# A change to a kernel

A Trainium2 kernel in raw Bass. Each change is traced through the code before it is run; then its result is given, and at the end why.

## The inputs

The reference program's inputs, by name, type and shape:

~~~text
x: float32 [3125, 256]
src: int32 [100000]
dst: int32 [100000]
edge_attr_64: float32 [100000, 64]
edge_weight: float32 [100000]
L0_gnn_W1: float32 [256, 256]
L0_gnn_att_src1: float32 [4, 64]
L0_gnn_att_dst1: float32 [4, 64]
L0_gnn_b1: float32 [256]
L0_gnn_W2: float32 [256, 256]
L0_gnn_att_src2: float32 [4, 64]
L0_gnn_att_dst2: float32 [4, 64]
L0_gnn_b2: float32 [256]
L1_gnn_Wq: float32 [256, 256]
L1_gnn_bq: float32 [256]
L1_gnn_Wk: float32 [256, 256]
L1_gnn_bk: float32 [256]
L1_gnn_Wv: float32 [256, 256]
L1_gnn_bv: float32 [256]
L2_gnn_W: float32 [320, 256]
L2_gnn_b: float32 [256]
L2_gnn_gamma: float32 [256]
L2_gnn_beta: float32 [256]
L3_gnn_W: float32 [4, 256, 64]
L3_gnn_a_self: float32 [4, 64]
L3_gnn_a_neigh: float32 [4, 64]
L3_gnn_bias: float32 [4, 64]
~~~

## The kernel

This version passes the check below. Parts that the changes do not touch are left out, as marked.

~~~python
from contextlib import ExitStack
import concourse.bass as bass
from concourse import mybir
P = 128
ALU = mybir.AluOpType
ACT = mybir.ActivationFunctionType
F32 = mybir.dt.float32
BF16 = mybir.dt.bfloat16
I32 = mybir.dt.int32
U32 = mybir.dt.uint32
AX = mybir.AxisListType
ENG = mybir.EngineType
N, D, E, DE = 3125, 256, 100000, 64
# ... lines 14 to 16 left out
STEP = 16
HALF = 8
QUAD = 4
T = -(-(E // P + 1) // STEP) * STEP
EP = T * P
U = -(-(T + NB - 1) // STEP) * STEP
# ... lines 23 to 25 left out
TURNS = U // STEP
PADNODE = NP - 1
ACCW = D + 8
TABW = D + 4
MASKW = 3 * P + 1
BUFS = 3
# ... lines 32 to 37 left out
        self.sem, self.n = sem, 0
    def up(self, instruction, by=1):
# ... lines 40 to 44 left out
def gnn_kernel(nc, x_in, src_in, dst_in, attr_in, ew_in, W1, as1, ad1, b1, W2, as2, ad2, b2, Wq, bq, Wk, bk, Wv, bv,
               L2W, L2b, L2g, L2be, L3W, L3as, L3an, L3b, out, upto=99, dumps=None):
    ctx = ExitStack()
    def sb(name, shape, dt=F32, c=ctx):
        return c.enter_context(nc.sbuf_tensor(name, shape, dt))
# ... lines 50 to 54 left out
    class Phase:
# ... lines 56 to 58 left out
        def sem(self, name):
            s = nc.alloc_semaphore(f"{name}_{taken[0]}")
            self.sems.append(s)
            return s
        def end(self):
            nc.clear_and_free_semaphores(self.sems)
            nc.all_engine_barrier()
    def copy(eng, to, of):
        return eng.tensor_scalar(to, of, 1.0, None, ALU.mult)
# ... lines 68 to 73 left out
    earlier = sb("earlier", [P, P])
# ... lines 75 to 100 left out
        ph = Phase()
# ... lines 102 to 157 left out
        ph = Phase()
# ... lines 159 to 180 left out
    def sort_by_source():
        with ExitStack() as c:
# ... lines 183 to 190 left out
            rows, made, turned, copied, saved = (ph.sem(n) for n in ("srt_rows", "srt_made", "srt_turned", "srt_copied", "srt_saved"))
            with ExitStack() as c2:
# ... lines 193 to 199 left out
                with nc.Block() as block:
                    @block.sync
                    def _(eng):
                        eng.dma_start(rec[:, :, :, :].rearrange("p c e f -> p c (e f)"),
                                      order["d"]["recs"].rearrange("(c p e) f -> p c (e f)", p=TR, e=P))\
                            .then_inc(rows, 16)
# ... lines 206 to 212 left out
                    def _(eng):
                        st = Steps(made)
                        eng.wait_ge(rows, 16)
# ... lines 216 to 241 left out
            with ExitStack() as c2:
# ... lines 243 to 249 left out
                with nc.Block() as block:
                    @block.vector
                    def _(eng):
                        eng.memset(zero[:, :], 0.0).then_inc(hot, 2)
                        with eng.Fori(0, T // STEP) as i:
                            for h in range(2):
                                hs, ts = slice(h * HALF, (h + 1) * HALF), bass.ds(i * STEP + h * HALF, HALF)
                                eng.wait_ge(summed, i * STEP + HALF * (h + 1))
# ... lines 258 to 271 left out
                    def _(eng):
                        eng.sem_inc(summed, STEP)
                        eng.wait_ge(hot, 2)
                        eng.matmul(hist[:, :], zero[:, :], zero[:, 0:NB], start=True, stop=False, skip_group_check=True)
                        with eng.Fori(0, T // STEP) as i:
                            for k in range(STEP):
                                if k % HALF == 0:
                                    eng.wait_ge(hot, i * 4 + 2 * (k // HALF) + 4)
# ... lines 280 to 293 left out
            with ExitStack() as c2:
# ... lines 295 to 310 left out
                with nc.Block() as block:
                    @block.sync
                    def _(eng):
                        with eng.Fori(0, TT) as i:
                            for h in range(2):
                                eng.wait_ge(hot, i * LOOPV + (LOOPV // 2) * (h + 1))
                                for rowbuf, rows_d in ((krow, keyrow_f), (lrow, lorow_f)):
                                    eng.dma_start(
                                        rowbuf[:, h, :],
                                        rows_d[bass.ds(i * STEP + h * HALF, HALF), :].rearrange("(o t) e -> o (t e)", o=1)
                                        .to_broadcast([P, HALF * P])).then_inc(rowin[h], 16)
                    @block.vector
                    def _(eng):
                        eng.sem_inc(hot, LOOPV)
                        with eng.Fori(0, TT) as i:
# ... lines 326 to 331 left out
                            for h in range(2):
                                eng.wait_ge(rowin[h], i * 32 + 32)
                                own(eng.tensor_scalar(lot[:, h, :], lrow[:, h, :], iota_col[:, :], None, ALU.is_equal))
                                for k in range(h * HALF, (h + 1) * HALF + 1):
# ... lines 336 to 343 left out
                                    if k > h * HALF:
                                        eng.wait_ge(picked, i * STEP + k)
                                        own(eng.scalar_tensor_tensor(
                                            out=junk2[:, (k - 1) % HALF, :], in0=got[:, (k - 1) % 2, 0:NB], scalar=1.0,
                                            in1=ohh[:, k - 1, :], op0=ALU.mult, op1=ALU.mult,
                                            accum_out=before[:, k - 1:k]), wait=(k == (h + 1) * HALF))
# ... lines 350 to 369 left out
                    def _(eng):
                        with eng.Fori(0, TT) as i:
                            for k in range(STEP):
                                eng.wait_ge(count_done, i * STEP + k + 1)
                                eng.activation(base[:, k % 2, :], hist[:, :], ACT.Copy).then_inc(base_ready, 1)
                    @block.gpsimd
                    def _(eng):
                        eng.sem_inc(sent, 2)
                        def scatter(i, h):
                            eng.wait_ge(hot, i * LOOPV + (LOOPV + (LOOPV // 2) * (h + 1)))
                            eng.sem_inc(seen, 1)
# ... lines 381 to 385 left out
                        def release(i, h):
                            for k in range(h * HALF, (h + 1) * HALF):
                                eng.wait_ge(landed[k], i * 16 + 16)
                            eng.sem_inc(sent, 1)
# ... lines 390 to 399 left out
    def units(o):
        od = order[o]
        with ExitStack() as c:
# ... lines 403 to 439 left out
            with nc.Block() as block:
# ... lines 441 to 521 left out
                def _(eng):
# ... lines 523 to 533 left out
                    eng.wait_ge(chain, marks["rows"])
# ... lines 535 to 561 left out
                def _(eng):
# ... lines 563 to 567 left out
                    eng.wait_ge(chain, marks["rows"])
# ... lines 569 to 576 left out
    def dense(tag, given, norm, mats, w_ap=None, b_aps=(), scores=None, stores=(), gathered=None, counted=None):
        M = len(mats)
        with ExitStack() as c:
            W = sb(f"dn_w_{tag}", [P, 2, M * D], F32, c)
            B = sb(f"dn_b_{tag}", [P, max(1, len(b_aps)), D], F32, c)
            V = sb(f"dn_v_{tag}", [P, 2, D], F32, c)
# ... lines 583 to 595 left out
            with nc.Block() as block:
                @block.sync
                def _(eng):
                    for dst, src in w_ap:
                        eng.dma_start(dst(W), src).then_inc(wl, 16)
                    for j, b in enumerate(b_aps):
                        eng.dma_start(B[:, j, :], flat(b).to_broadcast([P, D])).then_inc(wl, 16)
# ... lines 603 to 622 left out
                def _(eng):
                    eng.wait_ge(wl, 16 * n_w)
                    with eng.Fori(0, NB) as i:
# ... lines 626 to 630 left out
                        eng.wait_ge(outed, i * per + M)
# ... lines 632 to 637 left out
                def _(eng):
# ... lines 639 to 653 left out
                    eng.sem_inc(outed, per - (len(counted) if counted else 0))
# ... lines 655 to 662 left out
                    def finish_block(i, more):
# ... lines 664 to 674 left out
                        for m, dest in enumerate(mats):
                            if counted and m in counted:
                                heads = counted[m]
                                own(eng.tensor_tensor(
                                    dest[:, bi, 0:D + heads].rearrange("p o (h f) -> p (o h) f", h=heads)[:, :, 0:D // heads],
                                    pM[:, m, 0:D].rearrange("p (h f) -> p h f", h=heads),
                                    B[:, m, :].rearrange("p (h f) -> p h f", h=heads), ALU.add), wait=False)
# ... lines 682 to 684 left out
                            else:
                                own(copy(eng, dest[:, bi, 0:D], pM[:, m:m + 1, 0:D]), wait=bool(scores))
                        if scores:
# ... lines 688 to 690 left out
                            for j in range(2):
                                to = node_a[:, bi, D:TABW] if j == gathered else score_own[:, bi, :]
# ... lines 693 to 700 left out
        ph = Phase()
# ... lines 702 to 724 left out
    class Turn:
# ... lines 726 to 728 left out
        def plus(self, d):
            return Turn(self.i, self.k + d, self.bufs)
    class Ops:
        def __init__(self, sem, names, lead):
            self.sem, self.names, self.lead = sem, names, lead
            self.place = {n: k + 1 for k, n in enumerate(names)}
            self.k, self.behind = 0, 0
        def at(self, name, turn):
            return (turn.n + self.lead) * len(self.names) + self.place[name]
        def skip(self, *names):
            for n in names:
                assert self.names[self.k] == n, (self.names[self.k], n)
                self.k = (self.k + 1) % len(self.names)
                self.behind += 1
        def did(self, name, instruction):
            assert self.names[self.k] == name, (self.names[self.k], name)
            instruction.then_inc(self.sem, 1 + self.behind)
            self.k, self.behind = (self.k + 1) % len(self.names), 0
    def attend(tag, o, table, kind):
        od = order[o]
        H, F = 4, D // 4
        own_max = kind == "self"
        KX = 2 if own_max else 1
        C = 4 * KX
        CW = F + KX
        W = H * CW
        R = H * STEP
# ... lines 756 to 761 left out
        under = ["end", "top", "under"] + (["firsts"] if own_max else []) + ["shrink"]
        V = (["rescale", "rows0"] + scored + ["rows1", "add0", "add1", "add2", "add3", "col1", "carried", "carry",
# ... lines 764 to 766 left out
        A = (["picked", "ext0", "away1", "hot1", "ext1", "away2", "hot2", "ext2", "far_r0", "hot_r0", "away3", "hot3", "ext3", "far_r1", "hot_r1", "exp", "alphas",
              "away0", "hot0", "parts", "own"] + (["selfs"] if own_max else []))
        M = ["scores", "mm0", "mm1", "mm2", "mm3", "trip1", "mm4", "mm5", "mm6", "mm7", "trip2", "mm8", "mm9", "mm10", "mm11",
             "trip3", "spread0", "trip4", "mm12", "mm13", "mm14", "mm15", "back_turned", "spread1", "joined"]
        with ExitStack() as c:
            ring = sb(f"at_ring_{tag}", [P, BUFS * STEP, TABW], F32, c)
# ... lines 773 to 784 left out
            fwd = sb(f"at_fwd_{tag}", [R, P], F32, c)
            full = sb(f"at_full_{tag}", [R, P], F32, c)
            bwd = sb(f"at_bwd_{tag}", [R, P], F32, c)
            top = sb(f"at_max_{tag}", [R, P], F32, c)
            begin = sb(f"at_begin_{tag}", [R, 1], F32, c)
            end = sb(f"at_end_{tag}", [R, 1], F32, c)
# ... lines 791 to 796 left out
            al = sb(f"at_al_{tag}", [P, KX, H, STEP], F32, c)
            factor = sb(f"at_factor_{tag}", [P, 1, H, 1], F32, c)
            hot = sb(f"at_hot_{tag}", [P, 2, QUAD, P], F32, c)
            rows = sb(f"at_rows_{tag}", [P, 2, QUAD, H, CW], F32, c)
# ... lines 801 to 811 left out
            vec, act, mat, fed, told = (ph.sem(n) for n in ("at_vector", "at_scalar", "at_tensor", "at_fed", "at_told"))
# ... lines 813 to 827 left out
            with nc.Block() as block:
                @block.sync
                def _(eng):
# ... lines 831 to 845 left out
                    def feed_rows(t, h):
                        eng.dma_start(rows_r[:, h, :], od["relrow"][bass.ds(t.n * STEP + h * HALF, HALF), :]
                                      .rearrange("(o t) e -> o (t e)", o=1).to_broadcast([P, HALF * P])).then_inc(rows_in[h], 16)
# ... lines 849 to 858 left out
                    def step(t, first):
                        if not first:
                            eng.wait_ge(vec, v.at("shrink", t.plus(-1)))
                        feed_masks(t.plus(2))
                        if not first:
                            eng.wait_ge(act, s.at("hot3", t.plus(-1)))
                        feed_nrel(t.plus(1))
                        eng.wait_ge(mat, m.at("scores", t))
# ... lines 867 to 878 left out
                def _(eng):
                    with eng.Fori(0, LAPS) as i:
                        for k in range(BUFS):
                            t = Turn(i, k)
                            eng.wait_ge(idx_in[t.slot], t.lap * 16 + 16)
                            for q in range(STEP // QUAD):
                                eng.wait_ge(vec, v.at(f"rows{q}", t.plus(-2)))
                                eng.sem_inc(fed, 1)
# ... lines 887 to 892 left out
                def _(eng):
# ... lines 894 to 898 left out
                    eng.memset(acc2[:, 0, :, :], 0.0).then_inc(vec, len(V) - 4)
                    eng.memset(acc2[:, 1, :, :], 0.0).then_inc(vec, len(V))
                    def step(t, sums, scores, spreads):
# ... lines 902 to 910 left out
                        def add(*us):
                            for u in us:
# ... lines 913 to 915 left out
                                eng.wait_ge(mat, m.at(f"mm{u}", t))
                                done("rescale" if u < 2 else f"add{u - 2}", t)
                                to = acc2[:, u % 2, bass.ds(gs[u], 1), 0:W]
                                v.did(f"add{u}", eng.tensor_tensor(to, to, po[:, u % 4:u % 4 + 1, 0:W], ALU.add))
                        def weigh_rows(q):
                            if not sums:
                                return v.skip(f"rows{q}")
                            us = slice(q * QUAD, (q + 1) * QUAD)
                            v.did(f"rows{q}", eng.tensor_tensor(
                                rows[:, q % 2, :, :, 0:F],
                                ring[:, a.slot * STEP + q * QUAD:a.slot * STEP + (q + 1) * QUAD, 0:D]
                                .rearrange("p u (h f) -> p u h f", h=H),
                                pe[:, 0:R].rearrange("p (h u) -> p h u", h=H)[:, :, us].rearrange("p h u -> p u h")
                                .rearrange("p u (h o) -> p u h o", o=1).to_broadcast([P, QUAD, H, F]), ALU.mult))
                        if sums:
                            done("factor", a)
                            to = acc2[:, :, bass.ds(gs[0], 1), 0:W].rearrange("p a o (h f) -> p (a o) h f", h=H)
# ... lines 933 to 938 left out
                        if scores:
                            eng.wait_ge(mat, m.at("scores", t))
# ... lines 941 to 955 left out
                            v.did("fwd", eng.tensor_tensor_scan(fwd[:, :], brk, tops_in, -BIG, ALU.add, ALU.max))
# ... lines 957 to 960 left out
                        if scores:
                            eng.wait_ge(mat, m.at("trip1", t))
# ... lines 963 to 974 left out
                        if scores:
                            eng.wait_ge(mat, m.at("trip2", t))
# ... lines 977 to 986 left out
                        if scores:
                            eng.wait_ge(mat, m.at("trip3", t))
# ... lines 989 to 995 left out
                        if scores:
                            eng.wait_ge(mat, m.at("trip4", t))
                            v.did("end", copy(eng, end[:, :], col4))
                            done("end", t)
                            v.did("top", eng.tensor_tensor_scan(top[:, ::-1], brk_after, full[:, ::-1], end[:, 0:1],
                                                                ALU.add, ALU.max))
                            done("top", t)
                            v.did("under", eng.tensor_tensor(
                                less[:, 0:EX].rearrange("r (k e) -> r k e", k=KX), logits[:, 1:1 + KX, :],
                                top[:, :].rearrange("r (o e) -> r o e", o=1).to_broadcast([R, KX, P]), ALU.subtract))
# ... lines 1006 to 1009 left out
                            v.did("shrink", eng.tensor_scalar(less[:, EX:EX + 1], begin[:, :], top[:, 0:1], 0.0,
                                                              ALU.subtract, ALU.min))
# ... lines 1012 to 1016 left out
                            v.did("factor", eng.tensor_scalar(
                                factor[:, :, :, :].rearrange("p a h o -> p (a h o)"), pe[:, KX * R:KX * R + H],
                                od["notfirst"][:, bass.ds(t.n, 1)], None, ALU.max))
# ... lines 1020 to 1023 left out
                    eng.tensor_tensor(acc2[:, 0, :, 0:W], acc2[:, 0, :, 0:W], acc2[:, 1, :, 0:W], ALU.add).then_inc(vec, 1)
                    eng.wait_ge(vec, v.at("add15", Turn(LAPS - 1, 3)) + 1)
                @block.tensor
                def _(eng):
                    def step(t, sums, scores, spreads):
                        a = t.plus(-1)
                        def reduce(q):
                            for j in range(QUAD):
# ... lines 1032 to 1035 left out
                                if j == 0:
                                    eng.wait_ge(vec, v.at(f"rows{q}", t))
# ... lines 1038 to 1042 left out
                        def trip(k, after, out, of, size):
# ... lines 1044 to 1046 left out
                            eng.sem_inc(told, 1)
# ... lines 1048 to 1061 left out
                        if scores:
# ... lines 1063 to 1065 left out
                            eng.sem_inc(told, 1)
# ... lines 1067 to 1083 left out
                        if scores:
                            eng.wait_ge(act, s.at("exp", t))
                            eng.sem_inc(told, 1)
# ... lines 1087 to 1104 left out
                def _(eng):
                    done = lambda name, t: eng.wait_ge(act, s.at(name, t))
                    def step(t, sums, scores, spreads):
                        a = t.plus(-1)
                        def one_hot(q, of, free):
                            if free is not None:
                                eng.wait_ge(mat, free)
# ... lines 1112 to 1119 left out
                        def extras(q, free):
                            eng.wait_ge(mat, free)
# ... lines 1122 to 1124 left out
                        if scores:
                            for q in range(STEP // QUAD):
                                eng.wait_ge(landed[t.slot][q], t.lap * 64 + 64)
                            if sums:
                                eng.wait_ge(mat, m.at("scores", a))
# ... lines 1130 to 1134 left out
                        def hot_rows(h):
# ... lines 1136 to 1138 left out
                            if scores:
                                eng.wait_ge(mat, m.at(f"spread{h}", a))
# ... lines 1141 to 1160 left out
                        if scores:
                            eng.wait_ge(vec, v.at("shrink", t))
                            s.did("exp", eng.activation(expd[:, :], less[:, :], ACT.Exp))
                            eng.wait_ge(mat, m.at("back_turned", t))
# ... lines 1165 to 1167 left out
                            one_hot(0, t, m.at("mm11", t) if sums else None)
                        else:
                            s.skip("exp", "alphas", "away0", "hot0")
                        if spreads:
                            eng.wait_ge(mat, m.at("spread1", t))
                            s.did("parts", eng.activation(parts[:, :, :, :],
                                                          pb[:, :, :, :].rearrange("p u k c -> p k c u"), ACT.Copy))
                            eng.wait_ge(mat, m.at("joined", t))
                            s.did("own", eng.activation(logits[:, 0, :], joined[0:R, :], ACT.Copy))
                            if own_max:
                                s.did("selfs", eng.activation(logits[:, 2, :], joined[R:2 * R, :], ACT.Copy))
# ... lines 1179 to 1181 left out
            ph.end()
    def attend_dot(tag, o, table, k_tab):
        od = order[o]
        H, F = 8, D // 8
        CW = F + 1
        W = H * CW
        R = H * STEP
        BUF = 2
# ... lines 1190 to 1198 stand in the diff
             "mm4", "mm5", "mm6", "mm7", "scores", "trip1", "mm8", "mm9", "trip2", "mm10", "mm11", "trip3", "mm12", "mm13",
             "trip4", "mm14", "mm15", "back_turned"]
        with ExitStack() as c:
            ring = sb(f"ad_ring_{tag}", [P, BUF * STEP, D + W], F32, c)
            idx = sb(f"ad_idx_{tag}", [P, BUF, STEP], U32, c)
            nrel = sb(f"ad_nrel_{tag}", [P, BUF, STEP], F32, c)
            masks = sb(f"ad_masks_{tag}", [R, BUF, P + 1], F32, c)
            totf = sb(f"ad_totf_{tag}", [1, BUF, H, STEP], F32, c)
            totb = sb(f"ad_totb_{tag}", [1, BUF, H, STEP], F32, c)
            tot_last = sb(f"ad_totl_{tag}", [1, BUF], F32, c)
            rows_r = sb(f"ad_rr_{tag}", [P, 2, HALF * P], BF16, c)
            hot_r = sb(f"ad_hr_{tag}", [P, 2, HALF * P], F32, c)
            prod = sb(f"ad_prod_{tag}", [P, QUAD, D], F32, c)
            dots = sb(f"ad_dots_{tag}", [P, H, STEP], F32, c)
            fwd = sb(f"ad_fwd_{tag}", [R, P], F32, c)
            full = sb(f"ad_full_{tag}", [R, P], F32, c)
            bwd = sb(f"ad_bwd_{tag}", [R, P], F32, c)
            top = sb(f"ad_max_{tag}", [R, P], F32, c)
            begin = sb(f"ad_begin_{tag}", [R, 1], F32, c)
            end = sb(f"ad_end_{tag}", [R, 1], F32, c)
            line_f = sb(f"ad_linef_{tag}", [1, H, STEP], F32, c)
            line_b = sb(f"ad_lineb_{tag}", [1, H, STEP], F32, c)
            run_f = sb(f"ad_runf_{tag}", [1, H, STEP], F32, c)
            run_b = sb(f"ad_runb_{tag}", [1, H, STEP], F32, c)
# ... lines 1223 to 1228 stand in the diff
            tt = ps(f"ad_tt_{tag}", [P, 512], c)
            pe = ps(f"ad_pe_{tag}", [P, R + H], c)
            logits = tt[:, 0:P]
            row1, row3 = tt[0:1, P:P + R], tt[0:1, 2 * P:2 * P + R]
            col2, col4 = tt[0:R, 2 * P + R:2 * P + R + 1], tt[0:R, 2 * P + R + 1:2 * P + R + 2]
# ... lines 1234 to 1246 stand in the diff
                step(turn(0, 0), False, True, True)
                with step.eng.Fori(0, EVEN) as i:
                    for k in range(1, BUF + 1):
                        step(turn(i, k), True, True, True)
                step(last(1), True, True, True)
                step(last(2), True, True, False)
                step(last(3), True, False, False)
            with nc.Block() as block:
                @block.sync
                def _(eng):
# ... lines 1257 to 1261 left out
                    def feed_masks(t):
# ... lines 1263 to 1265 left out
                        for w, to in ((0, totf[:, t.slot, :, 1:STEP]), (1, totb[:, t.slot, :, 0:STEP - 1])):
                            eng.dma_start(to, od["totals"][w:w + 1, bass.ds(t.n * STEP + w, STEP - 1)]
                                          .rearrange("w (o u) -> w o u", o=1).to_broadcast([1, H, STEP - 1]))\
# ... lines 1269 to 1271 left out
                    def feed_rows(t, h):
                        eng.dma_start(rows_r[:, h, :], od["relrow"][bass.ds(t.n * STEP + h * HALF, HALF), :]
                                      .rearrange("(o t) e -> o (t e)", o=1).to_broadcast([P, HALF * P])).then_inc(rows_in[h], 16)
# ... lines 1275 to 1280 left out
                    for h in range(2):
                        eng.wait_ge(act, s.at(f"hot_r{h}", turn(0, -1)))
                        feed_rows(turn(0, 1), h)
                    def step(t, first, more):
                        if not first:
                            eng.wait_ge(vec, v.at("shrink", t.plus(-1)))
                        feed_masks(t.plus(1))
                        if more:
                            eng.wait_ge(vec, v.at("dot3", t))
                            feed_idx(t.plus(2))
                            eng.wait_ge(act, s.at("hot_r0", t))
                            feed_rows(t.plus(2), 0)
                        if not first:
                            eng.wait_ge(act, s.at("hot3", t))
                        feed_nrel(t.plus(1))
                        if more:
                            eng.wait_ge(act, s.at("hot_r1", t))
                            feed_rows(t.plus(2), 1)
                    step(turn(0, 0), True, True)
                    with eng.Fori(0, EVEN) as i:
                        for k in range(1, BUF + 1):
                            step(turn(i, k), False, True)
# ... lines 1303 to 1309 stand in the diff
                            eng.sem_inc(fed, 1)
                            for u in range(q * QUAD, (q + 1) * QUAD):
                                eng.indirect_dma_start(
# ... lines 1313 to 1322 stand in the diff
                    eng.memset(totf[:, :, :, 0:1], -BIG).then_inc(vec, 1)
                    eng.memset(totb[:, :, :, STEP - 1:STEP], -BIG).then_inc(vec, 1)
                    eng.memset(line_f[:, :, 0:1], -BIG).then_inc(vec, 1)
                    eng.memset(line_b[:, :, STEP - 1:STEP], -BIG).then_inc(vec, 1)
                    eng.memset(acc2[:, 0, :, :], 0.0).then_inc(vec, 1)
                    eng.memset(acc2[:, 1, :, :], 0.0).then_inc(vec, len(V) - 5)
                    def step(t, sums, scores, spreads):
                        a = t.plus(-1)
# ... lines 1331 to 1333 left out
                        if sums:
                            _, gs = nc.values_load_multi_w_load_instructions(
                                od["gof"][0:1, bass.ds(a.n * STEP, STEP)], engines=[ENG.DVE], min_val=0, max_val=NB,
                                skip_runtime_bounds_check_because="the table is clamped to NB on the chip")
                        def add(*us):
                            for u in us:
                                if not sums:
                                    v.skip(f"add{u}")
                                    continue
                                eng.wait_ge(mat, m.at(f"mm{u}", t))
                                done("rescale" if u < 2 else f"add{u - 2}", t)
                                to = acc2[:, u % 2, bass.ds(gs[u], 1), 0:W]
                                v.did(f"add{u}", eng.tensor_tensor(to, to, po[:, u % 4:u % 4 + 1, 0:W], ALU.add))
                        def weigh_rows(q):
                            if not sums:
                                return v.skip(f"rows{q}")
                            us = slice(q * QUAD, (q + 1) * QUAD)
                            to = ring[:, a.slot * STEP + q * QUAD:a.slot * STEP + (q + 1) * QUAD, D:D + W]\
                                .rearrange("p u (h f) -> p u h f", h=H)
                            v.did(f"rows{q}", eng.tensor_tensor(
                                to, to, pe[:, 0:R].rearrange("p (h u) -> p h u", h=H)[:, :, us].rearrange("p h u -> p u h")
                                .rearrange("p u (h o) -> p u h o", o=1).to_broadcast([P, QUAD, H, CW]), ALU.mult))
                        def products(p):
# ... lines 1357 to 1363 left out
                            eng.wait_ge(mat, m.at(f"keys{p}", t))
# ... lines 1365 to 1374 left out
                        if sums:
                            eng.wait_ge(mat, m.at("back_turned", a))
                        weigh_rows(0)
# ... lines 1378 to 1380 left out
                        weigh_rows(1)
                        if sums:
                            done("factor", a)
                            to = acc2[:, :, bass.ds(gs[0], 1), 0:W].rearrange("p a o (h f) -> p (a o) h f", h=H)
                            v.did("rescale", eng.tensor_tensor(to, to, factor[:, :, :, :].to_broadcast([P, 2, H, CW]),
                                                               ALU.mult))
                        else:
                            v.skip("rescale")
                        products(2)
                        products(3)
                        dot(1)
                        add(0, 1, 2, 3)
# ... lines 1393 to 1399 stand in the diff
                        add(4)
                        if scores:
                            eng.wait_ge(mat, m.at("scores", t))
                            eng.wait_ge(masks_in[t.slot], t.lap * (16 * (H + 3)) + 16 * (H + 3))
                            v.did("fwd", eng.tensor_tensor_scan(fwd[:, :], brk, logits, -BIG, ALU.add, ALU.max))
# ... lines 1405 to 1411 stand in the diff
                            done("col1", t)
                            v.did("carried", eng.tensor_tensor_scan(line(run_f[:, :, :]), line(totf[:, t.slot, :, :]),
                                                                    line(line_f[:, :, :]), -BIG, ALU.add, ALU.max))
                            done("carried", t)
                            v.did("carry", eng.scalar_tensor_tensor(
                                out=line_f[:, :, 0], in0=run_f[:, :, STEP - 1], scalar=tot_last[:, t.slot:t.slot + 1],
# ... lines 1418 to 1421 left out
                        if scores:
                            eng.wait_ge(mat, m.at("trip2", t))
                            v.did("begin", copy(eng, begin[:, :], col2))
# ... lines 1425 to 1432 left out
                        if scores:
                            eng.wait_ge(mat, m.at("trip3", t))
                            v.did("col2", copy(eng, line_b[:, :, 0:STEP - 1], row3_h[:, :, 1:STEP]))
# ... lines 1436 to 1442 left out
                        if scores:
                            eng.wait_ge(mat, m.at("trip4", t))
                            v.did("end", copy(eng, end[:, :], col4))
                            done("end", t)
                            v.did("top", eng.tensor_tensor_scan(top[:, ::-1], brk_after, full[:, ::-1], end[:, 0:1],
                                                                ALU.add, ALU.max))
                            done("top", t)
                            v.did("under", eng.tensor_tensor(less[:, 0:P], logits, top[:, :], ALU.subtract))
                            v.did("shrink", eng.tensor_scalar(less[:, P:P + 1], begin[:, :], top[:, 0:1], 0.0,
                                                              ALU.subtract, ALU.min))
                        else:
                            v.skip("end", "top", "under", "shrink")
# ... lines 1455 to 1465 stand in the diff
                    eng.tensor_tensor(acc2[:, 0, :, 0:W], acc2[:, 0, :, 0:W], acc2[:, 1, :, 0:W], ALU.add).then_inc(vec, 1)
                    eng.wait_ge(vec, v.at("add15", last(3)) + 1)
                @block.tensor
                def _(eng):
                    def step(t, sums, scores, spreads):
                        a = t.plus(-1)
                        gs = None
                        if scores:
                            _, gs = nc.values_load_multi_w_load_instructions(
                                od["gof"][0:1, bass.ds(t.n * STEP, STEP)], engines=[ENG.PE], min_val=0, max_val=NB,
                                skip_runtime_bounds_check_because="the table is clamped to NB on the chip")
                        def keys(p):
# ... lines 1478 to 1483 left out
                            elif sums:
                                eng.wait_ge(vec, v.at(f"prod{p + 6}", a))
                            for u in range(2 * p, 2 * p + 2):
                                mm = eng.matmul(pk[:, p % 2, (u % 2) * D:(u % 2 + 1) * D],
                                                hot_r[:, u // HALF, (u % HALF) * P:(u % HALF + 1) * P],
                                                k_tab[:, bass.ds(gs[u], 1), 0:D].rearrange("p o d -> p (o d)"),
                                                start=True, stop=True)
                            m.did(f"keys{p}", mm)
                        def reduce(*us):
                            for u in us:
                                if not sums:
                                    m.skip(f"mm{u}")
# ... lines 1496 to 1502 stand in the diff
                                                           ring[:, a.slot * STEP + u, D:D + W],
                                                           start=True, stop=True))
                        def trip(k, after, out, of, size):
                            if not scores:
                                return m.skip(f"trip{k}")
                            eng.wait_ge(vec, v.at(after, t))
                            eng.sem_inc(told, 1)
# ... lines 1510 to 1516 left out
                        if scores:
                            eng.wait_ge(vec, v.at("dot3", t))
                            eng.sem_inc(told, 1)
# ... lines 1520 to 1522 left out
                        trip(1, "fwd", row1, fwd[:, P - 1:P], R)
# ... lines 1524 to 1530 left out
                        if scores:
                            eng.wait_ge(act, s.at("exp", t))
                            eng.sem_inc(told, 1)
# ... lines 1534 to 1538 left out
                    eng.sem_inc(mat, len(M))
# ... lines 1540 to 1542 left out
                def _(eng):
                    done = lambda name, t: eng.wait_ge(act, s.at(name, t))
                    def step(t, sums, scores, spreads):
                        a = t.plus(-1)
                        def one_hot(q, of, free):
                            if free is not None:
                                eng.wait_ge(mat, free)
# ... lines 1550 to 1557 left out
                        def hot_rows(h):
# ... lines 1559 to 1561 left out
                            if scores:
                                eng.wait_ge(mat, m.at(f"keys{4 * h + 3}", t))
# ... lines 1564 to 1567 left out
                        if sums:
# ... lines 1569 to 1572 left out
                        hot_rows(0)
                        if sums:
                            one_hot(3, a, m.at("mm7", t))
                        else:
                            s.skip("away3", "hot3")
                        hot_rows(1)
                        if scores:
                            eng.wait_ge(vec, v.at("shrink", t))
                            s.did("exp", eng.activation(expd[:, :], less[:, :], ACT.Exp, scale=float(F) ** -0.5))
                            eng.wait_ge(nrel_in[t.slot], t.lap * 16 + 16)
                            one_hot(0, t, m.at("mm11", t) if sums else None)
                        else:
                            s.skip("exp", "away0", "hot0")
                    step.eng = eng
                    step(turn(0, -1), False, False, True)
                    run(step)
            ph.end()
    def load_columns(o):
        od = order[o]
        ph = Phase()
        loaded = ph.sem("col_loaded")
        with nc.Block() as block:
# ... lines 1595 to 1599 left out
        ph.end()
    def load_nodes():
        ph = Phase()
# ... lines 1603 to 1619 left out
    def adder(eng, i, n, per, vec, gs, own, sums, out_ps, width, wait_mm):
        last = {0: -1, 1: 0}
        def add(q):
            for j in range(QUAD):
                wait_mm(q * QUAD + j)
                eng.wait_ge(vec, i * per + (per + last[j % 2]))
                g = bass.ds(gs[q * QUAD + j], 1)
                to = sums[j % 2][:, g, 0:width]
# ... lines 1628 to 1630 left out
    def join_sums(eng, vec, per, sums, width):
        eng.wait_ge(vec, (TURNS + 1) * per)
        eng.tensor_tensor(sums[0][:, :, 0:width], sums[0][:, :, 0:width], sums[1][:, :, 0:width], ALU.add).then_inc(vec, 1)
        eng.wait_ge(vec, (TURNS + 1) * per + 1)
    def aggregate_edges(tag, o, table, we_ap):
# ... lines 1636 to 1638 left out
        with ExitStack() as c:
            ring = sb(f"ae_ring_{tag}", [P, STEP, D], F32, c)
# ... lines 1641 to 1647 left out
            sums = (acc, acc_odd)
# ... lines 1649 to 1652 left out
            seen, fed = ph.sem("ae_seen"), ph.sem("ae_fed")
            told, warmed = ph.sem("ae_told"), ph.sem("ae_warmed")
# ... lines 1655 to 1658 left out
            with nc.Block() as block:
                @block.gpsimd
                def _(eng):
                    with eng.Fori(0, TURNS) as i:
                        for q in range(STEP // QUAD):
                            eng.wait_ge(copied, i * (STEP // QUAD) + q + 1)
                            eng.sem_inc(fed, 1)
# ... lines 1666 to 1684 left out
                def _(eng):
                    eng.activation(msg[:, 0, 0, 0:1], eps[:, :], ACT.Silu).then_inc(warmed, 1)
                    eng.wait_ge(warmed, 1)
                    def feed(i, q):
                        eng.sem_inc(seen, 1)
                        eng.activation(idx[:, q * QUAD:(q + 1) * QUAD], od["oth_sb"][:, bass.ds(i * STEP + q * QUAD, QUAD)],
                                       ACT.Copy).then_inc(copied, 1)
# ... lines 1692 to 1755 left out
                def _(eng):
                    eng.wait_ge(wl, 16)
                    eng.sem_inc(turned, 4)
                    def turn(i, q):
                        eng.wait_ge(featin[q], i * 64 + 64)
                        eng.sem_inc(told, 1)
                        for j in range(QUAD):
                            mm = eng.transpose(pT[0:DE, q % 2, j * P:(j + 1) * P], feat[:, q * QUAD + j, :], ident[:, :])
                        mm.then_inc(turned, 1)
# ... lines 1765 to 1798 left out
    def finish(tag, kind, vecs=(), guard=0.0):
        H = 8 if kind == "dot_add" else 4
        F = D // H
        with ExitStack() as c:
            B = sb(f"fi_b_{tag}", [P, max(1, len(vecs)), D], F32, c)
# ... lines 1804 to 1813 left out
            with nc.Block() as block:
                @block.sync
                def _(eng):
                    for j, v in enumerate(vecs):
                        eng.dma_start(B[:, j, :], v.to_broadcast([P, D])).then_inc(loaded, 16)
                @block.vector
                def _(eng):
                    st = Steps(chain)
                    own = lambda ins: st.own(eng, ins)
                    A = acc[:, 0:NB, 0:D]
# ... lines 1824 to 1827 left out
                    if kind in ("gat", "gat_add"):
                        Ah = acc[:, 0:NB, 0:H * (F + 2)].rearrange("p b (h f) -> p b h f", h=H)
                        sums, selfs, Ah = Ah[:, :, :, F], Ah[:, :, :, F + 1], Ah[:, :, :, 0:F]
                    elif kind in ("dot_add", "relu_add"):
                        Ah = acc[:, 0:NB, 0:H * (F + 1)].rearrange("p b (h f) -> p b h f", h=H)
                        sums, Ah = Ah[:, :, :, F], Ah[:, :, :, 0:F]
# ... lines 1834 to 1881 left out
        ph = Phase()
# ... lines 1883 to 1910 left out
    for tag, W, vs, vd, b, norm, kind in (("0a", W1, as1, ad1, b1, True, "gat"), ("0b", W2, as2, ad2, b2, False, "gat_add")):
# ... lines 1912 to 1958 left out
~~~

## The check

Each version is built for the chip and then run in the instruction-level simulator with its race detector on. The run must end, and the outputs must be finite and agree with the reference within bounds. A version can fail by a data race, a semaphore race, a deadlock, NaN or inf, wrong values, a read of memory that it has not written, or a refusal by the build. The simulator fills memory that was never written with NaN and refuses most reads of bytes that still belong to an earlier tile.

## Change 1, to the kernel above

~~~diff
--- before.py
+++ after.py
@@ -1190,9 +1190,10 @@
         PAIRS = STEP // 2
         EVEN = TURNS // BUF - 1
         V = ["rows0", "prod0", "prod1", "dot0", "rows1", "rescale", "prod2", "prod3", "dot1", "add0", "add1", "add2", "add3",
-             "prod4", "prod5", "dot2", "rows2", "prod6", "prod7", "dot3", "add4", "fwd", "add5", "add6", "add7", "rows3",
+             "prod4", "prod5", "dot2", "prod6", "prod7", "dot3", "add4", "fwd", "add5", "add6", "add7",
              "col1", "carried", "carry", "add8", "add9", "begin", "full", "bwd", "add10", "add11", "col2", "back",
-             "add12", "add13", "end", "top", "under", "shrink", "add14", "add15", "factor"]
+             "add12", "add13", "end", "top", "under", "shrink", "add14", "add15", "weights", "factor"]
+        B = ["rows2", "rows3"]
         A = ["away1", "hot1", "away2", "hot2", "far_r0", "hot_r0", "away3", "hot3", "far_r1", "hot_r1", "exp",
              "away0", "hot0"]
         M = ["keys0", "keys1", "mm0", "mm1", "mm2", "mm3", "keys2", "keys3", "keys4", "keys5", "keys6", "keys7",
@@ -1223,6 +1224,7 @@
             less = sb(f"ad_less_{tag}", [R, P + 1], F32, c)
             expd = sb(f"ad_exp_{tag}", [R, P + 1], F32, c)
             factor = sb(f"ad_factor_{tag}", [P, 1, H, 1], F32, c)
+            al = sb(f"ad_al_{tag}", [P, H, HALF], F32, c)
             hot = sb(f"ad_hot_{tag}", [P, 2, QUAD, P], F32, c)
             po = ps(f"ad_po_{tag}", [P, 4, 512], c)
             pk = ps(f"ad_pk_{tag}", [P, 2, 512], c)
@@ -1234,13 +1236,14 @@
             row1_h, row3_h = (r.rearrange("o (h u) -> o h u", h=H) for r in (row1, row3))
             line = lambda ap: ap.rearrange("o h u -> o (h u)")
             ph = Phase()
-            vec, act, mat, fed, told = (ph.sem(n) for n in ("ad_vector", "ad_scalar", "ad_tensor", "ad_fed", "ad_told"))
+            vec, act, mat, wtd, fed, told = (
+                ph.sem(n) for n in ("ad_vector", "ad_scalar", "ad_tensor", "ad_weighted", "ad_fed", "ad_told"))
             landed = [[ph.sem(f"ad_landed{b}_{q}") for q in range(4)] for b in range(BUF)]
             idx_in = [ph.sem(f"ad_idx_in{b}") for b in range(BUF)]
             nrel_in = [ph.sem(f"ad_nrel_in{b}") for b in range(BUF)]
             masks_in = [ph.sem(f"ad_masks_in{b}") for b in range(BUF)]
             rows_in = [ph.sem(f"ad_rows_in{h}") for h in range(2)]
-            v, s, m = Ops(vec, V, 1), Ops(act, A, 1), Ops(mat, M, 1)
+            v, s, m, g = Ops(vec, V, 1), Ops(act, A, 1), Ops(mat, M, 1), Ops(wtd, B, 0)
             turn = lambda i, k: Turn(i, k, BUF)
             last = lambda k: Turn(EVEN, k, BUF)
             def run(step):
@@ -1303,7 +1306,15 @@
                     step(last(1), False, False)
                 @block.gpsimd
                 def _(eng):
-                    def gather(t):
+                    def weigh_rows(q, t):
+                        if q == 2:
+                            eng.wait_ge(vec, v.at("weights", t.plus(-1)))
+                        u = t.plus(-1).slot * STEP + q * QUAD
+                        to = ring[:, u:u + QUAD, D:D + W].rearrange("p u (h f) -> p u h f", h=H)
+                        g.did(f"rows{q}", eng.tensor_tensor(
+                            to, to, al[:, :, (q - 2) * QUAD:(q - 1) * QUAD].rearrange("p h u -> p u h")
+                            .rearrange("p u (h o) -> p u h o", o=1).to_broadcast([P, QUAD, H, CW]), ALU.mult))
+                    def gather(t, more=True):
                         eng.wait_ge(idx_in[t.slot], t.lap * 16 + 16)
                         for q in range(STEP // QUAD):
                             eng.wait_ge(mat, m.at(f"mm{q * QUAD + QUAD - 1}", t.plus(-1)))
@@ -1313,10 +1324,22 @@
                                     out=ring[:, t.slot * STEP + u, :], out_offset=None, in_=table,
                                     in_offset=bass.IndirectOffsetOnAxis(ap=idx[:, t.slot, u:u + 1], axis=0))\
                                     .then_inc(landed[t.slot][q], 16)
-                    with eng.Fori(0, TURNS // BUF) as i:
+                            if q == 0 and more:
+                                weigh_rows(3, t.plus(-1))
+                    g.skip("rows2", "rows3")
+                    eng.sem_inc(wtd, 2)
+                    g.behind = 0
+                    gather(turn(0, 0), False)
+                    gather(turn(0, 1), False)
+                    with eng.Fori(0, TURNS // BUF - 1) as i:
                         for k in range(BUF):
-                            gather(turn(i, k))
-                    gather(turn(TURNS // BUF, 0))
+                            weigh_rows(2, turn(i, k + 1))
+                            gather(turn(i, k + 2))
+                    weigh_rows(2, last(1))
+                    gather(last(2))
+                    for k in (2, 3):
+                        for q in (2, 3):
+                            weigh_rows(q, last(k))
                 @block.vector
                 def _(eng):
                     done = lambda name, t: eng.wait_ge(vec, v.at(name, t))
@@ -1393,7 +1416,6 @@
                         products(4)
                         products(5)
                         dot(2)
-                        weigh_rows(2)
                         products(6)
                         products(7)
                         dot(3)
@@ -1405,7 +1427,6 @@
                         else:
                             v.skip("fwd")
                         add(5, 6, 7)
-                        weigh_rows(3)
                         if scores:
                             eng.wait_ge(mat, m.at("trip1", t))
                             v.did("col1", copy(eng, line_f[:, :, 1:STEP], row1_h[:, :, 0:STEP - 1]))
@@ -1455,11 +1476,15 @@
                         add(14, 15)
                         if scores:
                             eng.wait_ge(mat, m.at("back_turned", t))
+                            if sums:
+                                eng.wait_ge(wtd, g.at("rows3", t))
+                            v.did("weights", copy(
+                                eng, al[:, :, :], pe[:, 0:R].rearrange("p (h u) -> p h u", h=H)[:, :, HALF:STEP]))
                             v.did("factor", eng.tensor_scalar(
                                 factor[:, :, :, :].rearrange("p a h o -> p (a h o)"), pe[:, R:R + H],
                                 od["notfirst"][:, bass.ds(t.n, 1)], None, ALU.max))
                         else:
-                            v.skip("factor")
+                            v.skip("weights", "factor")
                     step.eng = eng
                     run(step)
                     done("add15", last(3))
@@ -1496,7 +1521,10 @@
                                     continue
                                 q, j = divmod(u, QUAD)
                                 if j == 0:
-                                    eng.wait_ge(vec, v.at(f"rows{q}", t))
+                                    if q < 2:
+                                        eng.wait_ge(vec, v.at(f"rows{q}", t))
+                                    else:
+                                        eng.wait_ge(wtd, g.at(f"rows{q}", t))
                                     eng.wait_ge(act, s.at(f"hot{q}", t if q else a))
                                 eng.wait_ge(vec, v.at(f"add{u - 4}", t) if u >= 4 else v.at(f"add{u + 12}", a))
                                 m.did(f"mm{u}", eng.matmul(po[:, u % 4, 0:W], hot[:, q % 2, j, :],
~~~

### Trace

1. Hunks, in order.
- `V` loses `rows2`/`rows3` and gains `weights` before `factor`. `B = ["rows2", "rows3"]` is new.
- `al` is a new SBUF tile `[P, H, HALF]`, fp32, 256 bytes per partition.
- Semaphore `wtd` and `g = Ops(wtd, B, 0)` are new.
- GpSimd gets `weigh_rows(q, t)` on `ring[..., D:D+W]` with `al`, and its gather loop is re-cut.
- VectorE drops `weigh_rows(2)` and `weigh_rows(3)`, and adds a copy `pe -> al` behind a wait on `wtd`.
- TensorE's wait for quads 2 and 3 moves from `vec` to `wtd`.

2. Turn numbers. T = 49 * 16 = 784. If the unseen `NB` is 25 (3125 nodes over 128), U = 816 and `TURNS` = 51, so `EVEN` = 24 and `last(k)` has n = 48 + k. `run` then makes steps 0, 1..48, 49, 50, 51, and data turns 0..50 are gathered.
GpSimd gathers 0 and 1. It then loops i = 0..23 with `weigh_rows(2, turn(i, k + 1))` for steps 1..48 and `gather(turn(i, k + 2))` for 2..49. After that come `rows2` of step 49, gather 50, and both quads of steps 50 and 51. Inside `gather(t)` the call `weigh_rows(3, t.plus(-1))` gives `rows3` for steps 1..49. Each of the steps 1..51 gets each quad once, and turns 0..50 are each gathered once.

3. Does `wtd` count agree with `g.at`? Lead is 0, so `rows2` of step n is 2n + 1 and `rows3` is 2n + 2. `g.skip` sets `behind` to 2, `eng.sem_inc(wtd, 2)` pays it, and `g.behind = 0` clears it. Step 1 then reaches 3 and 4; step 25 reaches 51 and 52; step 51 reaches 103 and 104. The order of calls is always rows2, rows3, so the assert in `did` holds through the `Fori`. Only GpSimd increments `wtd`, and its queue is strict FIFO in the Trainium skill's PSUM page, so no other increment can meet a wait.

4. Does `V` still match the code? The body now runs products 4 and 5, dot 2, products 6 and 7, dot 3, add 4, fwd, add 5 to 7, col1. The list reads the same. After `add15` come `weights` and `factor`, done together or skipped together. The opening increments are four memsets at 1, one at 1 and one at `len(V) - 5`, which sums to `len(V)` at any length. The final `v.at("add15", last(3)) + 1` still holds, because the skipped `weights` and `factor` come after `add15` and add nothing.

5. Is `al` correct in content? `pe[:, 0:R]` viewed as (h u), columns `HALF:STEP`, gives u = 8..15. `al[:, :, (q - 2) * QUAD:(q - 1) * QUAD]` is 0:4 for q = 2, which is u 8..11, and 4:8 for q = 3, which is u 12..15. These equal the removed block's `us`.

6. Can `al` be overwritten early or read early? `weights` of step t follows `eng.wait_ge(wtd, g.at("rows3", t))`, and `rows3` of step t is the last reader of the weights of turn t - 1. Step 0 has no earlier reader. `rows2` of step t waits for `v.at("weights", t.plus(-1))`, and `rows3` follows it on the same queue. At t = 1 the value waited for is `len(V)` plus the place of `weights`, met in step 0. At t = 51 it is met in step 50, which has `scores` true.

7. Is the ring data there before GpSimd multiplies? GpSimd has no wait on `landed`, and issuing the gather does not mean that it landed. VectorE's products 0..7 of turn t - 1 read the gathered rows before `dot3`, and `weights` of t - 1 comes later on that queue. The landing waits stand in lines left out. That chain runs through vector instructions into the `vec` wait, so rows2 is ordered behind whatever landing waits the products had. The old in-place multiply sat on the same vector queue.

8. Can a new gather overwrite rows still being weighted? `gather(t + 1)` fills the slot of turn t - 1, with quad q waiting for `mm{4q+3}` of step t. Quad 0 goes to u 0..3 while rows3 touches u 12..15. Quad 2 needs `mm11`, quad 3 needs `mm15`; `mm8` and `mm12` wait on `wtd` for rows2 and rows3. In-order matmuls make `mm11` and `mm15` follow. VectorE's remaining `rows0`/`rows1` touch u 0..7 and its products read columns 0:D, so these do not overlap GpSimd's bytes.

9. Deadlock around the later rows3? In step t: rows2 needs weights of t - 1. `gather(t + 1)` then needs its indices, fed after `dot3` of t - 1, and `mm3` of t, which needs rows0 only. Rows3 follows without waiting for `mm7`. `mm12` follows rows3, `add12` follows `mm12`, and `shrink`, `exp`, `back_turned` and `weights` follow in turn. The wait for rows3 in `weights` is already met by then, since `add15` has passed. First trip: gather 1, quad 3, waits for `mm15` of step 0, counted when `back_turned` of step 0 is done; that step needs only gather 0. Last trips: steps 50 and 51 need no further gather, and their rows2/rows3 need weights of 49 and 50. No cycle closes.

10. Are the operands legal? The Trainium skill's PSUM page bars GpSimd from PSUM. `to`, `al` and the output are all in SBUF, so the rule is met; only VectorE reads `pe`. The multiply has three free dims, with h and f stepping 33 and 1 in the ring and a zero step in `al`, as the vector form had. F = 32, CW = 33, W = 264 agree. The GPSIMD page warns of stale reads when one Pool instruction reads what another core wrote; rows2 and rows3 share no bytes, and each partition stays with its core.

11. PSUM `pe`: the copy waits for `back_turned`, after which TensorE's next write there belongs to step t + 1, behind `exp` of t + 1 and thus `shrink`. That is later than the copy and than rows0/rows1. No bank conflict appears. The removed vector blocks carried no separate wait.

12. Remaining doubts: lines left out might still name `v.at("rows2")` or assign `g`; no printed line does. `al` adds only 256 bytes, and the SBUF total cannot be formed.

13. Weighing: no fault was found. The riskiest access is GpSimd's in-place multiply of the ring with no `landed` wait of its own; `eng.wait_ge(vec, v.at("weights", t.plus(-1)))` closes it through VectorE. The forecast is that the version passes.

Verdict before the run: it passes the check (chance of passing: 86 in 100).

### Result

The version passed the check. It also gave the right result on a Trainium2 chip.

## Why change 1 passed

A near version failed with a data race:

~~~text
PsumBankConflict: PSUM bank conflict (core 0): DVE READ(ad_pe_1) and the earlier Activation READ(ad_pe_1) both use PSUM bank 7, partitions 0-31, and nothing orders them: the earlier instruction is Activation instruction #4340 and engine DVE is only synchronized with Activation instructions through #4339.
Prior Instruction I-14907 : ACT Activation wait:S[ad_tensor_18]>=60 out=[dt.float32@ad_al_1_set:[[64, 128], [1, 64]]] in=[dt.float32@ad_pe_1_set+8:[[136, 128], [16, 8], [1, 8]], 0, 1, 0] func=ActivationFunctionType.Copy  update:S[ad_scalar_18]++1
[cut]
~~~

From that version to this one (the hunks that bear on the fault; 2 others are left out):

~~~diff
--- before.py
+++ after.py
@@ -1477,9 +1477,13 @@
                         if scores:
                             eng.wait_ge(mat, m.at("back_turned", t))
+                            if sums:
+                                eng.wait_ge(wtd, g.at("rows3", t))
+                            v.did("weights", copy(
+                                eng, al[:, :, :], pe[:, 0:R].rearrange("p (h u) -> p h u", h=H)[:, :, HALF:STEP]))
                             v.did("factor", eng.tensor_scalar(
                                 factor[:, :, :, :].rearrange("p a h o -> p (a h o)"), pe[:, R:R + H],
                                 od["notfirst"][:, bass.ds(t.n, 1)], None, ALU.max))
                         else:
-                            v.skip("factor")
+                            v.skip("weights", "factor")
                     step.eng = eng
                     run(step)
@@ -1604,13 +1608,8 @@
                             eng.wait_ge(vec, v.at("shrink", t))
                             s.did("exp", eng.activation(expd[:, :], less[:, :], ACT.Exp, scale=float(F) ** -0.5))
-                            eng.wait_ge(mat, m.at("back_turned", t))
-                            if sums:
-                                eng.wait_ge(wtd, g.at("rows3", t))
-                            s.did("weights", eng.activation(
-                                al[:, :, :], pe[:, 0:R].rearrange("p (h u) -> p h u", h=H)[:, :, HALF:STEP], ACT.Copy))
                             eng.wait_ge(nrel_in[t.slot], t.lap * 16 + 16)
                             one_hot(0, t, m.at("mm11", t) if sums else None)
                         else:
-                            s.skip("exp", "weights", "away0", "hot0")
+                            s.skip("exp", "away0", "hot0")
                     step.eng = eng
                     step(turn(0, -1), False, False, True)
~~~

The easiest place to break was `pe`, the PSUM tile holding the spread weights. The copy into `al` reads the u 8..15 columns of `pe[:, 0:R]` and `factor` reads `pe[:, R:R + H]`, both once `back_turned` is done. Here both are VectorE reads, `v.did("weights", copy(` directly before `v.did("factor", ...`, so no two engines read that bank. GpSimd reads `al` instead of `pe`, behind `eng.wait_ge(vec, v.at("weights", t.plus(-1)))`.

In the near version `s.did("weights", eng.activation(` did the copy on ScalarE. The message names that ACT read, waiting for `ad_tensor_18` >= 60. `M` has 30 names, so 60 is `back_turned` of step 0. The cut message does not name the DVE instruction; it is likely `factor` of that step, which waits for the same value and nothing of ScalarE's copy.

The deciding rule is in both the message and the Trainium skill's PSUM page: two engines in one bank and quadrant must be ordered, read against read included; the page adds disjoint columns. The page measured such pairs raising an error on trn2. In the kernel before the change, the printed `pe` readers, `weigh_rows` and `factor`, were all on VectorE.

The trace in hindsight. Steps 10 and 11 decided it: only VectorE reads `pe`, and the next TensorE write comes later.

Step 9, "which needs rows0 only", is false: the first matmul of the quad also waits for `hot0` of `a`, and `mm3` for `add15` of `a`. None of these needs rows2 or rows3 of step t, so no cycle arises.

Step 12, "no printed line does", is false: `g = bass.ds(gs[q * QUAD + j], 1)` stands in `adder`, and `attend` prints `v.at(f"rows{q}", t)`. Both use their own local names, so nothing breaks.

Step 2 assumed `NB` is 25. Steps 7, 8 and 11 rested on left-out landing waits, product operands and `pe` writes; the simulator pass settles these and the unsummed SBUF space for the checker, and the chip gave the right result.

To carry over. When a copy out of PSUM is added so that GpSimd can use the values, list every engine that reads that bank after the same wait; keep the reads on one engine or order them by semaphore, even where the columns are disjoint.
